# A change to a kernel

A Trainium2 kernel in raw Bass. Each change is traced through the code before it is run; then its result is given, and at the end why.

## The inputs

From the reference program:

~~~python
kernel_name = 'mk_conv_preact_d4_conv_nhwc768_r4_5d7ad4'
~~~

The reference program's inputs, by name, type and shape:

~~~text
x: float32 [8, 32, 32, 192]
L0_conv_w_qkv: float32 [192, 576]
L0_conv_b_qkv: float32 [576]
L0_conv_w_proj: float32 [192, 192]
L0_conv_b_proj: float32 [192]
L0_conv_rel_pos_h: float32 [63, 16]
L0_conv_rel_pos_w: float32 [63, 16]
L1_conv_registers: float32 [16, 192]
L1_conv_qkv_w: float32 [576, 192]
L1_conv_qkv_b: float32 [576]
L1_conv_out_w: float32 [192, 192]
L1_conv_out_b: float32 [192]
L2_conv_qkv_w: float32 [576, 192]
L2_conv_qkv_b: float32 [576]
L2_conv_proj_w: float32 [192, 192]
L2_conv_proj_b: float32 [192]
L2_conv_rel_pos_h: float32 [63, 16]
L2_conv_rel_pos_w: float32 [63, 16]
L3_conv_sin: float32 [32, 32, 16]
L3_conv_cos: float32 [32, 32, 16]
L3_conv_mask: float32 [12, 1024, 1024]
L3_conv_wq: float32 [192, 192]
L3_conv_bq: float32 [192]
L3_conv_wk: float32 [192, 192]
L3_conv_bk: float32 [192]
L3_conv_wv: float32 [192, 192]
L3_conv_bv: float32 [192]
L3_conv_lepe_w: float32 [5, 5, 1, 192]
L3_conv_lepe_b: float32 [192]
L3_conv_wo: float32 [192, 192]
L3_conv_bo: float32 [192]
~~~

## The kernel

This version passes the check below. Parts that the changes do not touch are left out, as marked.

~~~python
from contextlib import ExitStack
import numpy as np
import concourse.bass as bass
from concourse import mybir
ALU = mybir.AluOpType
ACT = mybir.ActivationFunctionType
AX = mybir.AxisListType
F32, BF16 = mybir.dt.float32, mybir.dt.bfloat16
P = 128
IMAGES, SIDE, CHANNELS, HEADS = 8, 32, 192, 12
TOKENS = SIDE * SIDE
DIM = CHANNELS // HEADS
GROUPS = 3
G = HEADS // GROUPS
HALF = CHANNELS // 2
CHUNKS = TOKENS // P
TILES = CHUNKS * G
Q = 32
BANK = 512
SCALE = float(DIM) ** -0.5
# ... lines 21 to 28 left out
def alone(eng):
    eng.nop(nofuse=True)
def need(eng, sem, value, solo=False):
    if isinstance(value, int) and value <= 0:
        return
    eng.wait_ge(sem, value)
    if solo:
        alone(eng)
def images(eng, body):
    body(0, 0, False)
    body(1, 1, False)
    with eng.Fori(1, IMAGES // 2 - 1) as p:
        body(2 * p, 0, False)
        body(2 * p + 1, 1, False)
    body(IMAGES - 2, 0, False)
    body(IMAGES - 1, 1, True)
def normalise_block(nc, sems, name, x_in, xn_out, stream_out, bias, gavg, lepe=None):
    with ExitStack() as ctx:
        def sb(n, shape):
            return ctx.enter_context(nc.sbuf_tensor(f"{name}_{n}", shape, F32))
        def sem(n):
            return sems.enter_context(nc.semaphore(f"{name}_{n}"))
        X2 = sb("x", [HALF, 2, 2, TOKENS])
        XN2 = sb("xn", [HALF, 2, 2, TOKENS])
        ST2 = sb("stream", [HALF, 2, 2, TOKENS])
# ... lines 54 to 78 left out
            wv_sb = sb("wv", [HALF, 2, CHANNELS])
            bv_sb = sb("bv", [HALF, 2])
            lw_sb = sb("lw", [HALF, 2, TAPS * TAPS])
            lb_sb = sb("lb", [HALF, 2])
            wo_sb = sb("wo", [HALF, 2, CHANNELS])
# ... lines 84 to 93 left out
        block = ctx.enter_context(nc.Block())
# ... lines 95 to 207 left out
        def _(act):
            act.wait_ge(loaded_c, 16 * consts)
            if lepe:
                act.wait_ge(pad_set, 1)
            def image(b, slot, last):
                X, ST = X2[:, slot], ST2[:, slot]
                act.wait_ge(loaded_x, 16 * b + 16)
                alone(act)
                need(act, stored_st, 16 * (b - 1), solo=True)
                nc.scalar.activation(ST[:, 0, :], X[:, 0, :], ACT.Identity, bias=bias_sb[:, 0:1])
                nc.scalar.activation(ST[:, 1, :], X[:, 1, :], ACT.Identity, bias=bias_sb[:, 1:2]).then_inc(st_ready, 1)
                if lepe:
                    act.wait_ge(v_ready, b + 1)
                    for m in range(2):
                        nc.scalar.activation(VP[:, m, 2:2 + SIDE, 2:2 + SIDE],
                                             ps_v[0:HALF, 2 * m:2 * m + 2, :].rearrange("p a (y x) -> p (a y) x", x=SIDE),
                                             ACT.Identity, bias=bv_sb[:, m:m + 1]).then_inc(v_padded, 1)
            images(act, image)
        @block.gpsimd
        def _(pool):
            nc.gpsimd.memset(power[:], -0.5).then_inc(powered, 1)
            pool.wait_ge(powered, 1)
            with pool.Fori(0, IMAGES) as b:
                pool.wait_ge(power_set, b + 1)
                nc.gpsimd.tensor_tensor(rstd[:], var[:], power[:], ALU.pow).then_inc(powered, 1)
def attend_block(nc, sems, name, kind, xn, stream, w, ident):
    rel, window, rotary = kind == "rel", kind == "window", kind == "rotary"
# ... lines 235 to 237 left out
    SLOTS = 4 if window else 2
    PROBS = 2 if rotary else 4
    PTSLOTS = 5 if rotary else 8
    UNITS = GROUPS * IMAGES
    YS = 1 if rotary else 2
    LAG = 0 if rotary else 1
    WIDTHS = [BANK, BANK] + ([P] if window else [])
    PIECES = len(WIDTHS)
    STARTS = [BANK * i for i in range(PIECES)]
    with ExitStack() as ctx:
        def sb(n, shape, dt=F32):
            return ctx.enter_context(nc.sbuf_tensor(f"{name}_{n}", shape, dt))
        def sem(n):
            return sems.enter_context(nc.semaphore(f"{name}_{n}"))
        S = ctx.enter_context(nc.psum_tensor(f"{name}_S", [P, SLOTS, KEYS], F32))
        PT = ctx.enter_context(nc.psum_tensor(f"{name}_PT", [P, 2, BANK], F32))
        O = ctx.enter_context(nc.psum_tensor(f"{name}_O", [P, BANK], F32))
        M = ctx.enter_context(nc.psum_tensor(f"{name}_M", [P, BANK], F32))
        ident_sb = sb("ident", [P, P])
        wo_sb = sb("wo", [P, CHANNELS])
        wv_sb = sb("wv", [HALF, 2, G * DIM])
        bv_sb = sb("bv", [G * DIM, 1])
        XTOK = BANK if rotary else KTOK
        X = sb("X", [HALF, 2, XTOK])
        PTS = sb("PTS", [P, PTSLOTS, KEYS])
        OSB = sb("OSB", [P, BANK])
        Y = sb("Y", [HALF, YS, BANK])
        VT = OSB[0:G * DIM, :] if rotary else sb("VT", [G * DIM, BANK])[:]
        V = sb("V", [P, 2, VC, G, DIM])
        PROB = sb("PROB", [P, PROBS, KEYS])
        nmax = sb("nmax", [P, 4])
        sums = sb("sums", [P, TILES])
        inverse = sb("inverse", [P, TILES // 2])
        KK = sb("KK", [P if rel else DIM * len(PAIRS), 2, G, KTOK], BF16)
        if rel:
# ... lines 273 to 275 left out
            QC = sb("QC", [DIM, G, TOKENS])
            RHW = sb("RHW", [2 * Q, G, TOKENS])
            RP = sb("RP", [2 * Q, PARTS, G, TOKENS], BF16)
            tab_h = sb("tab_h", [DIM, 2 * SIDE - 1])
            tab_w = sb("tab_w", [DIM, 2 * SIDE - 1])
        else:
            QQ = sb("QQ", [DIM * len(PAIRS), G, TOKENS], BF16)
        whole = sb("whole", [P, BANK])
        inverse_wide = (whole if rotary else sb("inverse_wide", [P, BANK]))[:].rearrange("p (t x) -> p t x", x=Q)
# ... lines 285 to 299 left out
        NW = len(weights)
# ... lines 301 to 308 left out
        consts_loaded = sem("consts_loaded")
        loaded = sem("loaded")
# ... lines 311 to 322 left out
        SPLIT_STEPS, REL_STEPS = 4, 3 * G if rel else 0
        UNIT_STEPS = SPLIT_STEPS * PIECES + REL_STEPS
# ... lines 325 to 328 left out
        s_ready = sem("s_ready")
        max_done = sem("max_done")
        exp_done = sem("exp_done")
        turned = sem("turned")
        evac_dve, evac_act = sem("evac_dve"), sem("evac_act")
        pv_done = sem("pv_done")
        o_out = sem("o_out")
        wo_loaded = sem("wo_loaded")
        y_stored = [sem(f"y_stored{s}") for s in range(YS)]
# ... lines 338 to 340 left out
        LOADS = NW + (3 if rotary else 1)
# ... lines 342 to 355 left out
        jobs = []
        def job(step, pe, dve=(), act=()):
            jobs.append((step, pe, list(dve), list(act)))
        def project(w_sb, rows, half):
            def run(n, par):
                cols = slice(STARTS[half], STARTS[half] + WIDTHS[half])
                if rotary:
                    cols = slice(0, BANK)
                    if half == 1:
                        nc.tensor.wait_ge(loaded_more, 16 * 3 * (n + 1))
                        alone(nc.tensor)
                for k in range(2):
                    last = nc.tensor.matmul(M[0:rows, 0:cols.stop - cols.start], w_sb[:, k, :], X[:, k, cols],
                                            start=k == 0, stop=k == 1)
                return last
            return run
# ... lines 372 to 401 left out
                    lambda par: nc.vector.tensor_scalar(whole[:], M[:], weights["bqk"][:, 0:1], None, ALU.add)])
# ... lines 403 to 462 left out
        TAIL_AT = {22: (0, 0), 24: (0, 1), 26: (0, 2)}
        TAIL_AFTER = {3: (1, 0), 4: (1, 1), 6: (1, 2)}
# ... lines 465 to 472 left out
        block = ctx.enter_context(nc.Block())
# ... lines 474 to 596 left out
            def unit(hg, b):
                n = hg * IMAGES + b + 2
                store_outputs(hg, b, 0)
                if rel:
                    split_pieces(n)
                    store_outputs(hg, b, 1)
                    split_relative(n)
                else:
                    store_outputs(hg, b, 1)
                    split_pieces(n)
# ... lines 607 to 629 left out
        def _(pe):
            def scores(u, par, tiles):
# ... lines 632 to 651 left out
                for one in todo:
                    for out_, q_, k_, *ends in one:
                        start, stop = ends or (True, True)
                        last = nc.tensor.matmul(out_, q_, k_, start=start, stop=stop)
                    last.then_inc(s_ready, 1)
            def turn(u, t):
                T = TILES * u + t
                pe.wait_ge(exp_done, T + 1)
                for h in range(TURNS):
# ... lines 661 to 666 left out
                    for j in range(4):
                        k = BANK * h + P * j
                        last = nc.tensor.transpose(PT[:, bank, P * j:P * j + P], PROB[:, t % PROBS, k:k + P], ident_sb[:])
                    last.then_inc(turned, 1)
            def output(u, par, c):
# ... lines 672 to 679 left out
                for i, (vj, j) in enumerate(blocks):
                    for g in range(G):
                        last = nc.tensor.matmul(O[Q * g:Q * g + DIM, P * (c % 4):P * (c % 4) + P], V[:, par, vj, g, :],
# ... lines 683 to 692 left out
            def tail(n, half, which, before):
                before()
                if which == 0:
                    pe.wait_ge(tail_dve, 4 * n + 2 * half + 1)
                    alone(pe)
                    for cc in range(4):
                        last = nc.tensor.matmul(M[:, P * cc:P * cc + P],
                                                inverse_wide[:, G * cc:G * cc + G, :].rearrange("p g x -> p (g x)"),
                                                ident_sb[:], start=True, stop=True)
                else:
# ... lines 703 to 707 left out
                    last = nc.tensor.matmul(M[0:HALF, :], wo_sb[:, m * HALF:(m + 1) * HALF],
                                            OSB[:], start=True, stop=True)
                last.then_inc(tail_ready, 1)
            def prologue():
                pe.wait_ge(consts_loaded, 16 * len(const))
                pe.wait_ge(w_scaled, PREPARED)
                for j in range(NJ):
                    prep(0, 0, j, (lambda j=j: prep_out(pe, 0, j - 1)) if j else (lambda: None))
            def body(u, par, first, last):
# ... lines 717 to 728 left out
                for t in range(TILES):
# ... lines 730 to 739 left out
                    if t in TAIL_AFTER and not first:
                        half, which = TAIL_AFTER[t]
# ... lines 742 to 747 left out
                    if t in TAIL_AT:
                        half, which = TAIL_AT[t]
                        tail(u, half, which, before)
                        before = lambda half=half, which=which: tail_out(pe, u, half, which)
            def epilogue():
                n = UNITS - 1
                output(n, 1, CHUNKS - 1)
                before = lambda: tail_out(pe, n, 0, 2)
                for half, which in TAIL_AFTER.values():
                    tail(n, half, which, before)
                    before = lambda half=half, which=which: tail_out(pe, n, half, which)
            pairs(pe, prologue, body, epilogue)
        @block.vector
        def _(eng):
            def scale_k(n):
                eng.wait_ge(loaded, 16 * LOADS * (n + 1))
                for ap in scaled:
                    last = nc.vector.tensor_scalar(ap, ap, SCALE, None, ALU.mult)
                last.then_inc(w_scaled, 1)
            def prep(n, par, j):
# ... lines 768 to 770 left out
                done = sum(count_dve[:j])
                for f in jobs[j][2]:
                    if f == "wait":
                        eng.wait_ge(prep_dve, PD * n + done)
# ... lines 775 to 780 left out
            def invert(n, half, split_before=0):
# ... lines 782 to 784 left out
                nc.vector.reciprocal(inverse[:], sums[:, 16 * half:16 * half + 16]).then_inc(inverted, 1)
# ... lines 786 to 788 left out
            def tail(n, half, which):
                if which:
                    return
                eng.wait_ge(o_out, 2 * n + half + 1)
                eng.wait_ge(tail_ready, 6 * n + 3 * half + 1)
                nc.vector.tensor_tensor(OSB[:], M[:], OSB[:], ALU.mult).then_inc(tail_dve, 1)
            def row_max(u, t):
                c, g = divmod(t, G)
                T = TILES * u + t
                eng.wait_ge(s_ready, T + 1)
                if rel:
                    nc.vector.tensor_reduce(nmax[:, t % 4:t % 4 + 1], S[:, t % SLOTS, :], AX.X, ALU.max,
                                            negate=True).then_inc(max_done, 1)
                    return
                need(eng, turned, TURNS * (T - PROBS + 1))
                if window:
                    add = mask_sb[:, 0 if c == 0 else 2 if c == CHUNKS - 1 else 1, :]
                else:
                    add = mask_sb[:, g, c, :]
                    if g == 0 and c % (CHUNKS // 2) == 0:
                        eng.wait_ge(mask_loaded[c // (CHUNKS // 2)], MASKS * (u + 1))
# ... lines 810 to 813 left out
            def evacuate(u, par, t):
# ... lines 815 to 817 left out
                eng.wait_ge(turned, TURNS * (TILES * u + t) + 1)
                if g == 0 or (rotary and g == 1):
                    pts_free(eng, u, par, t)
                nc.vector.tensor_copy(PTS[:, pts_slot(par, t), 0:BANK], PT[:, 0, :]).then_inc(evac_dve, 1)
            def prologue():
                nc.vector.memset(O[:], 0.0).then_inc(w_scaled, 1)
                eng.wait_ge(consts_loaded, 16 * len(const))
                if rel:
                    nc.vector.tensor_copy(KREL[:], PROB[:, 1, :]).then_inc(w_scaled, 1)
                    for p in range(2):
                        for g in range(G):
                            nc.vector.tensor_copy(KK[96:P, p, g, :], PROB[96:P, 0, :]).then_inc(w_scaled, 1)
                scale_k(0)
                for j in range(NJ):
                    prep(0, 0, j)
            def body(u, par, first, last):
# ... lines 834 to 854 left out
            def epilogue():
                n = UNITS - 1
                invert(n, 1)
                tail(n, 1, 0)
            pairs(eng, prologue, body, epilogue)
        @block.scalar
        def _(act):
# ... lines 862 to 867 left out
            def tail(n, half, which):
                if not which:
                    return
                k = 2 * half + which - 1
                act.wait_ge(tail_ready, 6 * n + 3 * half + which + 1)
                need(act, y_stored[k % YS], 16 * (4 // YS * n + k // YS))
                nc.scalar.copy(Y[:, k % YS, :], M[0:HALF, :]).then_inc(tail_act, 1)
            def exponential(u, t):
                T = TILES * u + t
                act.wait_ge(max_done, T + 1)
                if rel:
                    need(act, turned, TURNS * (T - PROBS + 1))
                src = S[:, t % SLOTS, :] if rel else PROB[:, t % PROBS, :]
                nc.scalar.activation(PROB[:, t % PROBS, :], src, ACT.Exp, bias=nmax[:, t % 4:t % 4 + 1],
                                     scale=1.0 if rel else -1.0, accum_out=sums[:, t:t + 1]).then_inc(exp_done, 1)
            def evacuate(u, par, t):
# ... lines 884 to 886 left out
                act.wait_ge(turned, TURNS * (TILES * u + t + 1))
# ... lines 888 to 890 left out
                nc.scalar.copy(PTS[:, pts_slot(par, t), k0:k0 + BANK], PT[:, 1, :]).then_inc(evac_act, 1)
            def outputs(u, half):
                act.wait_ge(pv_done, CHUNKS * u + 4 * half + 4)
                nc.scalar.copy(OSB[:], O[:]).then_inc(o_out, 1)
            def prologue():
                for j in range(NJ):
                    prep(0, 0, j)
            def body(u, par, first, last):
                exponential(u, 0)
                for t in range(TILES):
                    if t + 1 < TILES:
                        exponential(u, t + 1)
                    if t == 2 and not first:
                        outputs(u - 1, 1)
                    if t - 1 in TAIL_AFTER and not first:
                        tail(u - 1, *TAIL_AFTER[t - 1])
                    if t - 1 in job_at and not last:
                        prep(u + 1, 1 - par, job_at[t - 1])
                    if t - 1 in TAIL_AT:
                        tail(u, *TAIL_AT[t - 1])
                    if t == (20 if rotary else 18):
                        outputs(u, 0)
                    evacuate(u, par, t)
            def epilogue():
                n = UNITS - 1
                outputs(n, 1)
# ... lines 917 to 922 stand in the diff
    xn = scratch("xn_scratch")
    streams = [scratch(f"stream{i}") for i in range(3)] + [out]
    x = a["x"]
    sems = ExitStack()
    for i, kind in enumerate(("rel", "window", "rel", "rotary")):
        pre = f"L{i}_"
# ... lines 929 to 935 stand in the diff
    return w.reshape(2, HALF, -1).transpose(1, 0, 2)
def _by_group(w):
    return _halves(w).reshape(HALF, 2, GROUPS, G * DIM).transpose(2, 0, 1, 3)
def _spread_heads(w):
    z = np.zeros(w.shape[:-1] + (G, Q), w.dtype)
    z[..., 0:DIM] = w.reshape(w.shape[:-1] + (G, DIM))
    return z.reshape(w.shape[:-1] + (P,))
def _turn_pairs(w):
    return w.reshape(w.shape[:-1] + (-1, 2))[..., ::-1].reshape(w.shape)
def _layouts(inp):
    f = np.float32
    a = {}
    a["x"] = inp["x"].reshape(IMAGES, TOKENS, 2, HALF).transpose(0, 3, 2, 1)
    a["ident"] = np.eye(P, dtype=f)
# ... lines 950 to 955 left out
    wo = {0: inp["L0_conv_w_proj"], 1: inp["L1_conv_out_w"].T, 2: inp["L2_conv_proj_w"].T, 3: inp["L3_conv_wo"].T}
    bo = {0: inp["L0_conv_b_proj"], 1: inp["L1_conv_out_b"], 2: inp["L2_conv_proj_b"], 3: inp["L3_conv_bo"]}
    for i in range(4):
        if i == 3:
            (wq, wk, wv), (bq, bk, bv) = qkv[3], bias[3]
        else:
            wq, wk, wv = (qkv[i][:, n * CHANNELS:(n + 1) * CHANNELS] for n in range(3))
            bq, bk, bv = (bias[i][n * CHANNELS:(n + 1) * CHANNELS] for n in range(3))
        def by(b):
            return b.reshape(GROUPS, G * DIM)
        p = f"L{i}_"
        a[p + "wv"], a[p + "bv"] = _by_group(wv), by(bv)[:, :, None]
        a[p + "wo"] = _spread_heads(wo[i].T.reshape(CHANNELS, GROUPS, G * DIM).transpose(1, 0, 2)).transpose(0, 2, 1)
        a[p + "bo"] = bo[i].reshape(2, HALF).T
        if i in (0, 2):
            a[p + "wqk"] = np.concatenate([_by_group(wq), _by_group(wk)], axis=-1)
# ... lines 972 to 983 stand in the diff
                    a[p + "w" + n] = np.concatenate([_by_group(turned(wq)), _by_group(turned(wk))], axis=-1)
                    a[p + "b" + n] = np.concatenate([by(turned(bq)), by(turned(bk))], axis=-1)[:, :, None]
        if i == 1:
            regs = np.zeros((CHANNELS, P), f)
            regs[:, 0:REGS] = inp["L1_conv_registers"].T
            a[p + "regs"] = _halves(regs)
            mask = np.full((P, 3, KEYS_W), -1e30, f)
            for n, c, k0 in ((0, 0, 0), (1, 1, 0), (2, CHUNKS - 1, CHUNKS - 3)):
                q, k = P * c + np.arange(P), P * k0 + np.arange(3 * P)
                ok = np.ones((P, 3 * P), bool)
                for qi, ki in ((q // SIDE, k // SIDE), (q % SIDE, k % SIDE)):
                    start = np.clip(qi - WINDOW // 2, 0, SIDE - WINDOW)[:, None]
                    ok &= (ki[None, :] >= start) & (ki[None, :] < start + WINDOW)
                mask[:, n, 0:3 * P][ok] = 0
# ... lines 998 to 1020 left out
~~~

## The check

Each version is built for the chip and then run in the instruction-level simulator with its race detector on. The run must end, and the outputs must be finite and agree with the reference within bounds. A version can fail by a data race, a semaphore race, a deadlock, NaN or inf, wrong values, a read of memory that it has not written, or a refusal by the build. The simulator fills memory that was never written with NaN and refuses most reads of bytes that still belong to an earlier tile.

## Change 1, to the kernel above

~~~diff
--- before.py
+++ after.py
@@ -917,6 +917,562 @@
                 tail(n, 1, 1)
                 tail(n, 1, 2)
             pairs(act, prologue, body, epilogue)
+def attend_rel(nc, sems, name, xn, stream, w, ident):
+    UNITS = GROUPS * IMAGES
+    STEPS = 2 * CHUNKS
+    RING, PRING = 3, 4
+    AHEAD = 12
+    JOBS = {1: ("sel1", "qk0"), 2: ("inv1", "qk1"), 3: ("v",), 4: ("nm1", "wo10"), 5: ("wo11",), 6: ("rel0",),
+            8: ("rel1",), 9: ("sel0", "rel2"), 10: ("rel3",), 11: ("inv0",), 12: ("nm0", "wo00"), 13: ("wo01",)}
+    ORDER = [n for s in range(STEPS) for n in
+             [("st", s, pr, sd) for pr in range(2) for sd in range(2)] + list(JOBS.get(s, ()))]
+    AT = {n: i for i, n in enumerate(ORDER)}
+    BY_DVE = ("sel0", "sel1", "inv0", "inv1", "qk0", "qk1", "v")
+    TAIL1 = {"sel1", "inv1", "wo10", "wo11"}
+    MADE = {"qk0", "qk1", "rel0", "rel1", "rel2", "rel3"}
+    SKIP = {0: TAIL1, UNITS - 2: MADE, UNITS - 1: MADE | {"v", "nm0"}, UNITS: set(ORDER) - TAIL1}
+    START = [("qk0", 0), ("qk1", 0)] + [(f"rel{r}", 0) for r in range(4)] + [("qk0", 1), ("qk1", 1), ("v", 0)] + [
+        (f"rel{r}", 1) for r in range(4)] + [("nm0", 0)]
+    assert len(ORDER) % RING == 0
+    def kind(n):
+        return "dve" if n in BY_DVE else "act"
+    def tally(names, k):
+        return sum(k in ("pe", kind(n)) for n in names)
+    def used(u):
+        skip = SKIP.get(u, ()) if isinstance(u, int) else ()
+        return [n for n in ORDER if n not in skip]
+    def base(u, k):
+        started = tally([n for n, _ in START], k)
+        if isinstance(u, int) and u == 0:
+            return started
+        if isinstance(u, int) and u >= UNITS - 1:
+            return base(u - 1, k) + tally(used(u - 1), k)
+        return tally(ORDER, k) * u + started - tally(TAIL1, k)
+    def upto(u, n, k):
+        mine = used(u)
+        return base(u, k) + tally(mine[:mine.index(n) + 1], k)
+    def begun(n, v, k):
+        return tally([m for m, _ in START[:START.index((n, v)) + 1]], k)
+    def slot(n):
+        return AT[n] % RING
+    with ExitStack() as ctx:
+        def sb(n, shape):
+            return ctx.enter_context(nc.sbuf_tensor(f"{name}_{n}", shape, F32))
+        def sem(n):
+            return sems.enter_context(nc.semaphore(f"{name}_{n}"))
+        S = ctx.enter_context(nc.psum_tensor(f"{name}_S", [P, 2, 2, BANK], F32))
+        T = ctx.enter_context(nc.psum_tensor(f"{name}_T", [P, RING, BANK], F32))
+        O = ctx.enter_context(nc.psum_tensor(f"{name}_O", [P, BANK], F32))
+        QX = sb("QX", [P, 2, 2, 2, TOKENS])
+        KX = sb("KX", [P, 2, 2, TOKENS])
+        PROB = sb("PROB", [P, PRING, G, BANK])
+        V = sb("V", [P, 2, CHUNKS, G, 2 * DIM])
+        X = sb("X", [HALF, 2, 2, TOKENS])
+        whole = sb("whole", [P, 2, TOKENS])
+        QC = sb("QC", [DIM, G, TOKENS])
+        RL = sb("RL", [P, 4, BANK])
+        RF = sb("RF", [P, G, BANK])
+        OSB = sb("OSB", [P, BANK])
+        Y = sb("Y", [HALF, 2, BANK])
+        nmp = sb("nmp", [P, 2, 4, G, 2])
+        nm = sb("nm", [P, 2, 4, G])
+        MR = sb("MR", [G, 2, BANK])
+        inverse = sb("inverse", [P, 4 * G])
+        inverse_wide = sb("inverse_wide", [P, BANK])
+        ident_sb = sb("ident", [P, P])
+        tab_h = sb("tab_h", [DIM, 2 * SIDE - 1])
+        tab_w = sb("tab_w", [DIM, SIDE, SIDE])
+        tab_d = sb("tab_d", [DIM, SIDE, SIDE])
+        factor = sb("factor", [P, 1])
+        wqk_sb = sb("wqk", [HALF, 2, 2, P])
+        bqk_sb = sb("bqk", [P, 2, 1])
+        wv_sb = sb("wv", [HALF, 2, 2, G * DIM])
+        bv_sb = sb("bv", [P, 2, G * DIM])
+        wo_sb = sb("wo", [P, CHANNELS])
+        consts_loaded = sem("consts_loaded")
+        set_up = sem("set_up")
+        loaded = sem("loaded")
+        qc_moved = sem("qc_moved")
+        k_moved = sem("k_moved")
+        rows_moved = [sem(f"rows{h}_moved") for h in range(2)]
+        nm_moved = sem("nm_moved")
+        t_ready = sem("t_ready")
+        t_dve, t_act = sem("t_dve"), sem("t_act")
+        s_ready, s_done = sem("s_ready"), sem("s_done")
+        nm_ready = sem("nm_ready")
+        pv_done = sem("pv_done")
+        o_out = sem("o_out")
+        permuted = sem("permuted")
+        widened = sem("widened")
+        wo_loaded = sem("wo_loaded")
+        y_stored = [sem(f"y{s}_stored") for s in range(2)]
+        out_of = {"act": t_act, "dve": t_dve}
+        LOADS, ROWS = 16 * 5, 16 * 12
+        CONSTS = 16 * 5
+        SETUP = 3
+        def images(eng, body):
+            for hg in range(GROUPS):
+                first = 4 if hg == 0 else 0
+                for b in range(first):
+                    body(hg, b, b % 2)
+                with eng.Fori(first // 2, IMAGES // 2) as p:
+                    for par in range(2):
+                        body(hg, 2 * p + par, par)
+        block = ctx.enter_context(nc.Block())
+        @block.sync
+        def _(sp):
+            sp.dma_start(ident_sb[:], ident).then_inc(consts_loaded, 16)
+            sp.dma_start(tab_h[:], w["tab_h"]).then_inc(consts_loaded, 16)
+            sp.dma_start(tab_w[:], w["tab_w"]).then_inc(consts_loaded, 16)
+            for sd in range(2):
+                sp.dma_start(KX[64 * sd:64 * sd + 64].rearrange("p a b t -> p (a b) t"),
+                             w["ones"].unsqueeze(1).to_broadcast([64, 4, TOKENS])).then_inc(consts_loaded, 16)
+            def load(hg, b, par):
+                sp.dma_start(X[:, par], xn[b]).then_inc(loaded, 16)
+                sp.dma_start(wqk_sb[:, par], w["wqk"][hg]).then_inc(loaded, 16)
+                sp.dma_start(bqk_sb[:, par], w["bqk"][hg]).then_inc(loaded, 16)
+                sp.dma_start(wv_sb[:, par], w["wv"][hg]).then_inc(loaded, 16)
+                sp.dma_start(bv_sb[:, par], w["bvb"][hg]).then_inc(loaded, 16)
+            def lines(v, par, ready):
+                sp.wait_ge(t_dve, ready)
+                alone(sp)
+                for g in range(G):
+                    sp.dma_start(QC[:, g], whole[DIM * g:DIM * g + DIM, par]).then_inc(qc_moved, 16)
+            def maxima(u, par, qh, ready):
+                sp.wait_ge(t_act, ready)
+                alone(sp)
+                for g in range(G):
+                    row, cols = 64 * (g % 2) + 63, slice(qh * BANK, (qh + 1) * BANK)
+                    sp.dma_start(QX[row:row + 1, par, g // 2, :, cols],
+                                 MR[g:g + 1, qh].unsqueeze(1).to_broadcast([1, 2, BANK])).then_inc(nm_moved, 16)
+            def rows(v, par, half):
+                cols = slice(half * BANK, (half + 1) * BANK)
+                for sd in range(2):
+                    for j in range(2):
+                        sp.dma_start(QX[64 * sd:64 * sd + 16, par, :, j, cols],
+                                     RF[64 * half + 16 * j:64 * half + 16 * j + 16, sd:G:2]).then_inc(rows_moved[half], 16)
+                    for pr in range(2):
+                        sp.dma_start(QX[64 * sd + 32:64 * sd + 64, par, pr, :, cols],
+                                     RF[64 * half + 32:64 * half + 64, 2 * pr + sd].unsqueeze(1).to_broadcast([32, 2, BANK])
+                                     ).then_inc(rows_moved[half], 16)
+                    for pr in range(2):
+                        g = 2 * pr + sd
+                        sp.dma_start(QX[64 * sd + 16:64 * sd + 32, par, pr, :, cols],
+                                     whole[DIM * g:DIM * g + DIM, par, cols].unsqueeze(1).to_broadcast([DIM, 2, BANK])
+                                     ).then_inc(rows_moved[half], 16)
+            def keys(v, par):
+                for g in range(G):
+                    at = 64 * (g % 2) + 16
+                    sp.dma_start(KX[at:at + DIM, par, g // 2], whole[64 + DIM * g:64 + DIM * g + DIM, par]
+                                 ).then_inc(k_moved, 16)
+            def section(n, par, bring):
+                v, u = n - 1, n - 3
+                fixed = isinstance(n, int)
+                made, early, turned = not fixed or n <= UNITS, fixed and n <= 2, not fixed or 2 < n < UNITS + 2
+                if made:
+                    lines(v, 1 - par, begun("qk1", v, "dve") if early else upto(u, "qk1", "dve"))
+                if not early:
+                    maxima(u, 1 - par, 1, upto(u, "nm1", "act"))
+                if bring:
+                    if early:
+                        need(sp, t_dve, begun("v", 0, "dve") if n == 2 else 0)
+                    else:
+                        sp.wait_ge(t_dve, upto(u, "v", "dve"))
+                    alone(sp)
+                    bring()
+                if early and n == 2:
+                    maxima(0, 0, 0, begun("nm0", 0, "act"))
+                elif turned:
+                    maxima(n - 2, par, 0, upto(u, "nm0", "act"))
+                if made:
+                    sp.wait_ge(permuted, 16 * (v + 1))
+                    alone(sp)
+                    if not early:
+                        sp.wait_ge(t_ready, upto(u, ("st", CHUNKS - 1, 1, 1), "pe"))
+                    alone(sp)
+                    rows(v, 1 - par, 0)
+                    if not early:
+                        sp.wait_ge(t_ready, upto(u, ("st", STEPS - 1, 1, 1), "pe"))
+                        alone(sp)
+                    keys(v, 1 - par)
+                    rows(v, 1 - par, 1)
+            def image(hg, b, par):
+                n = hg * IMAGES + b
+                if isinstance(n, int) and n == 0:
+                    load(0, 0, 0)
+                else:
+                    section(n, par, lambda: load(hg, b, par))
+            images(sp, image)
+            for n in range(UNITS, UNITS + 3):
+                section(n, n % 2, None)
+        @block.gpsimd
+        def _(pool):
+            def permute(v, r, ready):
+                pool.wait_ge(t_act, ready)
+                if r == 0:
+                    for half in range(2):
+                        need(pool, rows_moved[half], ROWS * v)
+                alone(pool)
+                for quad in range(4):
+                    lines = slice(32 * quad, 32 * quad + 32)
+                    if quad % 2 == 0:
+                        src = RL[lines, r].rearrange("p (i g x) -> p i g x", g=G, x=SIDE)
+                        dst = RF[lines].rearrange("p g (i x) -> p i g x", x=SIDE)[:, 4 * r:4 * r + 4]
+                    else:
+                        src = RL[lines, r].rearrange("p (x g y) -> p x g y", g=G, y=16)
+                        dst = RF[lines].rearrange("p g (y x) -> p x g y", x=SIDE)[:, 8 * r:8 * r + 8]
+                    nc.gpsimd.tensor_copy(dst, src).then_inc(permuted, 1)
+            def widen(ready):
+                pool.wait_ge(t_dve, ready)
+                alone(pool)
+                nc.gpsimd.tensor_copy(inverse_wide[:].rearrange("p (t x) -> p t x", x=Q),
+                                      inverse[:].unsqueeze(2).to_broadcast([P, 4 * G, Q])).then_inc(widened, 1)
+            def store(b, half, ready):
+                for m in range(2):
+                    pool.wait_ge(t_act, ready[m])
+                    alone(pool)
+                    pool.dma_start(stream[b][:, m, half * BANK:(half + 1) * BANK], Y[:, m],
+                                   accum_op=ALU.add).then_inc(y_stored[m], 16)
+            def unit(hg, b, more):
+                u = hg * IMAGES + b
+                need(pool, t_ready, upto(u, "wo11", "pe") if not isinstance(u, int) or u else 0, solo=True)
+                pool.dma_start(wo_sb[:], w["wo"][hg]).then_inc(wo_loaded, 16)
+                if more:
+                    for r in range(2):
+                        permute(u + 2, r, upto(u, f"rel{r}", "act"))
+                widen(upto(u, "sel0", "dve"))
+                if more:
+                    for r in range(2, 4):
+                        permute(u + 2, r, upto(u, f"rel{r}", "act"))
+                store(b, 0, [upto(u, f"wo0{m}", "act") for m in range(2)])
+                widen(upto(u + 1, "sel1", "dve"))
+                store(b, 1, [upto(u + 1, f"wo1{m}", "act") for m in range(2)])
+            for v in range(2):
+                for r in range(4):
+                    permute(v, r, begun(f"rel{r}", v, "act"))
+            for hg in range(GROUPS):
+                last = hg == GROUPS - 1
+                if hg == 0:
+                    unit(0, 0, True)
+                with pool.Fori(int(hg == 0), IMAGES - 2 if last else IMAGES) as b:
+                    unit(hg, b, True)
+                if last:
+                    for b in range(IMAGES - 2, IMAGES):
+                        unit(hg, b, False)
+            for done in y_stored:
+                pool.wait_ge(done, 16 * 2 * UNITS)
+        def bodies(eng, prologue, body, epilogue):
+            prologue()
+            body(0, 0)
+            body(1, 1)
+            with eng.Fori(1, UNITS // 2 - 1) as p:
+                body(2 * p, 0)
+                body(2 * p + 1, 1)
+            body(UNITS - 2, 0)
+            body(UNITS - 1, 1)
+            epilogue()
+        def is_last(u):
+            return isinstance(u, int) and u == UNITS - 1
+        def maxed(u, par, s):
+            if s < STEPS - AHEAD:
+                return u, par, s + AHEAD
+            return u + 1, 1 - par, s - (STEPS - AHEAD)
+        @block.tensor
+        def _(pe):
+            def free(u, *names):
+                waits = {}
+                for n in names:
+                    mine = used(u)
+                    i = AT[n] - RING
+                    while i >= 0 and ORDER[i] not in mine:
+                        i -= RING
+                    if i >= 0:
+                        k = kind(ORDER[i])
+                        waits[k] = upto(u, ORDER[i], k)
+                    elif isinstance(u, int) and u == 0:
+                        for k in ("act", "dve"):
+                            waits.setdefault(k, base(0, k))
+                    else:
+                        back = used(u - 1)
+                        i += len(ORDER)
+                        while ORDER[i] not in back:
+                            i -= RING
+                        k = kind(ORDER[i])
+                        if k not in waits:
+                            waits[k] = upto(u - 1, ORDER[i], k)
+                        else:
+                            waits[k] = upto(u - 1, ORDER[i], k)
+                for k, value in waits.items():
+                    pe.wait_ge(out_of[k], value)
+            def transposed(u, par, s, pr):
+                qh, kc = divmod(s, CHUNKS)
+                free(u, ("st", s, pr, 0), ("st", s, pr, 1))
+                if pr == 0 and kc == 0:
+                    pe.wait_ge(nm_moved, 64 * (2 * u + qh + 1))
+                alone(pe)
+                for sd in range(2):
+                    lines = slice(64 * sd, 64 * sd + 64)
+                    nc.tensor.matmul(T[:, slot(("st", s, pr, sd))], KX[lines, par, pr, P * kc:P * kc + P],
+                                     QX[lines, par, pr, kc // 4, qh * BANK:(qh + 1) * BANK],
+                                     start=True, stop=True).then_inc(t_ready, 1)
+            def straight(w_, par, m, pr):
+                c, kh = divmod(m, 2)
+                need(pe, s_done, 32 * w_ + 2 * m + pr - 1)
+                if pr == 0 and m == 0:
+                    pe.wait_ge(k_moved, 64 * (w_ + 1))
+                if pr == 0 and m % 8 == 0:
+                    pe.wait_ge(rows_moved[m // 8], ROWS * (w_ + 1))
+                alone(pe)
+                for sd in range(2):
+                    lines = slice(64 * sd, 64 * sd + 64)
+                    nc.tensor.matmul(S[:, pr, sd], QX[lines, par, pr, kh, P * c:P * c + P],
+                                     KX[lines, par, pr, kh * BANK:(kh + 1) * BANK],
+                                     start=True, stop=True).then_inc(s_ready, 1)
+            def values(u, par, s):
+                qh, kc = divmod(s, CHUNKS)
+                pe.wait_ge(t_act, upto(u, ("st", s, 1, 1), "act"))
+                if kc == 0:
+                    need(pe, o_out, 2 * u + qh)
+                alone(pe)
+                for g in range(G):
+                    last = nc.tensor.matmul(O[Q * g:Q * g + Q], V[:, par, kc, g], PROB[:, s % PRING, g],
+                                            start=kc == 0, stop=kc == CHUNKS - 1)
+                last.then_inc(pv_done, 1)
+            def project(v, par, half, to):
+                pe.wait_ge(loaded, LOADS * (v + 1))
+                alone(pe)
+                for k in range(2):
+                    last = nc.tensor.matmul(T[:, to], wqk_sb[:, par, k], X[:, par, k, half * BANK:(half + 1) * BANK],
+                                            start=k == 0, stop=k == 1)
+                last.then_inc(t_ready, 1)
+            def project_v(par, to):
+                alone(pe)
+                for kc in range(CHUNKS):
+                    for k in range(2):
+                        last = nc.tensor.matmul(T[:, to, 64 * kc:64 * kc + 64], X[:, par, k, P * kc:P * kc + P],
+                                                wv_sb[:, par, k], start=k == 0, stop=k == 1)
+                last.then_inc(t_ready, 1)
+            def relative(v, r, to):
+                pe.wait_ge(qc_moved, 64 * (v + 1))
+                alone(pe)
+                for a in range(8):
+                    for half in range(2):
+                        x = 8 * r + a
+                        at = 64 * half
+                        last = nc.tensor.matmul(T[at + 32:at + 64, to, 64 * a:64 * a + 64], tab_d[:, x],
+                                                QC[:, :, half * BANK + x:(half + 1) * BANK:SIDE], start=True, stop=True)
+                        if a < 4:
+                            i = 16 * half + 4 * r + a
+                            nc.tensor.matmul(T[at:at + 32, to, P * a:P * a + P],
+                                             tab_h[:, SIDE - 1 - i:2 * SIDE - 1 - i],
+                                             QC[:, :, SIDE * i:SIDE * i + SIDE], start=True, stop=True)
+                last.then_inc(t_ready, 1)
+            def turn_max(u, qh, to):
+                pe.wait_ge(nm_ready, 2 * u + qh + 1)
+                alone(pe)
+                for c in range(4):
+                    last = nc.tensor.matmul(T[0:G, to, P * c:P * c + P], nm[:, qh, c], ident_sb[:], start=True, stop=True)
+                last.then_inc(t_ready, 1)
+            def tail(u, half, which, to, ready):
+                if which == "sel":
+                    pe.wait_ge(o_out, 2 * u + half + 1)
+                    alone(pe)
+                    for c in range(4):
+                        last = nc.tensor.matmul(T[:, to, G * c:G * c + G], OSB[:, P * c:P * c + P],
+                                                ident_sb[:, DIM:P:Q], start=True, stop=True)
+                elif which == "inv":
+                    pe.wait_ge(widened, 2 * u + half + 1)
+                    alone(pe)
+                    for c in range(4):
+                        last = nc.tensor.matmul(T[:, to, P * c:P * c + P], inverse_wide[:, P * c:P * c + P], ident_sb[:],
+                                                start=True, stop=True)
+                else:
+                    m = int(which[2])
+                    if m == 0:
+                        pe.wait_ge(t_dve, ready)
+                        pe.wait_ge(wo_loaded, 16 * (u + 1))
+                    alone(pe)
+                    last = nc.tensor.matmul(T[0:HALF, to], wo_sb[:, m * HALF:(m + 1) * HALF], OSB[:], start=True, stop=True)
+                last.then_inc(t_ready, 1)
+            def job(u, par, n):
+                if n not in used(u):
+                    return
+                free(u, n)
+                to = slot(n)
+                if n[:2] == "qk":
+                    project(u + 2, par, int(n[2]), to)
+                elif n == "v":
+                    project_v(1 - par, to)
+                elif n[:3] == "rel":
+                    relative(u + 2, int(n[3]), to)
+                elif n == "nm1":
+                    turn_max(u, 1, to)
+                elif n == "nm0":
+                    turn_max(u + 1, 0, to)
+                else:
+                    half = int(n[-2] if n[:2] == "wo" else n[-1])
+                    which = "wo" + n[-1] if n[:2] == "wo" else n[:3]
+                    tail(u - half, half, which, to, upto(u, f"inv{half}", "dve") if which == "wo0" else None)
+            def prologue():
+                pe.wait_ge(consts_loaded, CONSTS)
+                pe.wait_ge(set_up, SETUP)
+                alone(pe)
+                for i, (n, v) in enumerate(START):
+                    to = (i + 1) % RING
+                    if i >= RING:
+                        back = START[i - RING]
+                        pe.wait_ge(out_of[kind(back[0])], begun(*back, kind(back[0])))
+                    if n == "nm0":
+                        for m in range(8):
+                            for pr in range(2):
+                                straight(0, 0, m, pr)
+                        turn_max(0, 0, to)
+                    elif n == "v":
+                        project_v(0, to)
+                    elif n[:2] == "qk":
+                        project(v, v, int(n[2]), to)
+                    else:
+                        relative(v, int(n[3]), to)
+                for m in range(8, AHEAD):
+                    for pr in range(2):
+                        straight(0, 0, m, pr)
+            def body(u, par):
+                for s in range(STEPS):
+                    w_, wpar, m = maxed(u, par, s)
+                    for pr in range(2):
+                        transposed(u, par, s, pr)
+                        if not (is_last(u) and s >= STEPS - AHEAD):
+                            straight(w_, wpar, m, pr)
+                    if s:
+                        values(u, par, s - 1)
+                    elif not isinstance(u, int) or u:
+                        values(u - 1, 1 - par, STEPS - 1)
+                    for n in JOBS.get(s, ()):
+                        job(u, par, n)
+            def epilogue():
+                values(UNITS - 1, 1, STEPS - 1)
+                for n in ("sel1", "inv1", "wo10", "wo11"):
+                    job(UNITS, 0, n)
+            bodies(pe, prologue, body, epilogue)
+        @block.vector
+        def _(eng):
+            def row_max(w_, m, pr):
+                c, kh = divmod(m, 2)
+                qh, c = divmod(c, 4)
+                eng.wait_ge(s_ready, 64 * w_ + 4 * m + 2 * pr + 2)
+                nc.vector.tensor_reduce(nmp[:, qh, c, 2 * pr:2 * pr + 2, kh], S[:, pr], AX.X, ALU.max).then_inc(s_done, 1)
+            def combine(w_, qh):
+                eng.wait_ge(s_done, 32 * w_ + 16 * (qh + 1))
+                nc.vector.tensor_reduce(nm[:, qh], nmp[:, qh], AX.X, ALU.max, negate=True).then_inc(nm_ready, 1)
+            def take(n, to, ready, v, par, tail):
+                eng.wait_ge(t_ready, ready)
+                if n[:2] == "qk":
+                    half = int(n[2])
+                    alone(eng)
+                    ins = nc.vector.tensor_scalar(whole[:, par, half * BANK:(half + 1) * BANK], T[:, to],
+                                                  bqk_sb[:, par, 0:1], factor[:, 0:1], ALU.add, ALU.mult)
+                elif n == "v":
+                    need(eng, pv_done, STEPS * (v - 1))
+                    alone(eng)
+                    ins = nc.vector.tensor_tensor(
+                        V[:, par, :, :, 0:DIM], T[:, to].rearrange("p (c g d) -> p c g d", g=G, d=DIM),
+                        bv_sb[:, par].rearrange("p (g d) -> p g d", d=DIM).unsqueeze(1).to_broadcast([P, CHUNKS, G, DIM]),
+                        ALU.add)
+                elif n[:3] == "sel":
+                    need(eng, widened, tail, solo=True)
+                    ins = nc.vector.reciprocal(inverse[:], T[:, to, 0:4 * G])
+                else:
+                    alone(eng)
+                    ins = nc.vector.tensor_tensor(OSB[:], T[:, to], OSB[:], ALU.mult)
+                ins.then_inc(t_dve, 1)
+            def prologue():
+                nc.vector.memset(factor[0:64], 1.0)
+                nc.vector.memset(factor[64:P], SCALE).then_inc(set_up, 1)
+                nc.vector.memset(V[:, :, :, :, DIM:2 * DIM], 1.0).then_inc(set_up, 1)
+                eng.wait_ge(consts_loaded, CONSTS)
+                nc.vector.tensor_tensor(tab_d[:], tab_w[:], tab_w[:, :, SIDE - 1:SIDE].to_broadcast([DIM, SIDE, SIDE]),
+                                        ALU.subtract).then_inc(set_up, 1)
+                eng.wait_ge(set_up, SETUP)
+                alone(eng)
+                for i, (n, v) in enumerate(START):
+                    if n == "nm0":
+                        for m in range(8):
+                            for pr in range(2):
+                                row_max(0, m, pr)
+                        combine(0, 0)
+                    elif kind(n) == "dve":
+                        take(n, (i + 1) % RING, begun(n, v, "pe"), v, v, 0)
+                for m in range(8, AHEAD):
+                    for pr in range(2):
+                        row_max(0, m, pr)
+            def jobs(u, par, names):
+                for n in names:
+                    if n in used(u) and kind(n) == "dve":
+                        tail = 2 * u + (0 if n[-1] == "0" else -1)
+                        v, vpar = (u + 1, 1 - par) if n == "v" else (u + 2, par)
+                        take(n, slot(n), upto(u, n, "pe"), v, vpar, tail)
+            def body(u, par):
+                for s in range(STEPS):
+                    w_, _, m = maxed(u, par, s)
+                    if not (is_last(u) and s >= STEPS - AHEAD):
+                        for pr in range(2):
+                            row_max(w_, m, pr)
+                        if m % 8 == 7:
+                            combine(w_, m // 8)
+                    jobs(u, par, JOBS.get(s, ()))
+            def epilogue():
+                jobs(UNITS, 0, ("sel1", "inv1"))
+            bodies(eng, prologue, body, epilogue)
+        @block.scalar
+        def _(act):
+            def exponential(u, s, pr, sd):
+                act.wait_ge(t_ready, upto(u, ("st", s, pr, sd), "pe"))
+                if pr == 0 and sd == 0:
+                    need(act, pv_done, STEPS * u + s - PRING + 1, solo=True)
+                nc.scalar.activation(PROB[:, s % PRING, 2 * pr + sd], T[:, slot(("st", s, pr, sd))], ACT.Exp
+                                     ).then_inc(t_act, 1)
+            def outputs(u, half):
+                act.wait_ge(pv_done, STEPS * u + CHUNKS * (half + 1))
+                if half:
+                    act.wait_ge(t_ready, upto(u, "wo01", "pe"))
+                elif not isinstance(u, int) or u:
+                    act.wait_ge(t_ready, upto(u, "wo11", "pe"))
+                alone(act)
+                nc.scalar.copy(OSB[:], O[:]).then_inc(o_out, 1)
+            def take(n, to, ready, v, stores):
+                act.wait_ge(t_ready, ready)
+                if n[:3] == "rel":
+                    need(act, permuted, 16 * v, solo=True)
+                    ins = nc.scalar.copy(RL[:, int(n[3])], T[:, to])
+                elif n[:2] == "nm":
+                    ins = nc.scalar.copy(MR[:, int(n[2])], T[0:G, to])
+                else:
+                    m = int(n[3])
+                    need(act, y_stored[m], 16 * stores, solo=True)
+                    ins = nc.scalar.copy(Y[:, m], T[0:HALF, to])
+                ins.then_inc(t_act, 1)
+            def prologue():
+                for i, (n, v) in enumerate(START):
+                    if kind(n) == "act":
+                        take(n, (i + 1) % RING, begun(n, v, "pe"), v, 0)
+            def jobs(u, names):
+                for n in names:
+                    if n in used(u) and kind(n) == "act":
+                        take(n, slot(n), upto(u, n, "pe"), u + 2, 2 * u - (n[:3] == "wo1"))
+            def body(u, par):
+                for s in range(STEPS):
+                    for pr in range(2):
+                        for sd in range(2):
+                            exponential(u, s, pr, sd)
+                    if s == 0 and (not isinstance(u, int) or u):
+                        outputs(u - 1, 1)
+                    if s == CHUNKS:
+                        outputs(u, 0)
+                    jobs(u, JOBS.get(s, ()))
+            def epilogue():
+                outputs(UNITS - 1, 1)
+                jobs(UNITS, ("wo10", "wo11"))
+            bodies(act, prologue, body, epilogue)
 def program(nc, a, out):
     def scratch(n):
         return nc.dram_tensor(n, (IMAGES, HALF, 2, TOKENS), F32).ap()
@@ -929,7 +1485,10 @@
         w = {n[3:]: ap for n, ap in a.items() if n.startswith(pre)}
         lepe = {"wv": w["wv_all"], "bv": w["bv_all"], "lw": w["lw"], "lb": w["lb"], "wo": w["wo_all"]} if i == 3 else None
         normalise_block(nc, sems, f"n{i}", x, xn, streams[i], w["bo"], a["gavg"], lepe)
-        attend_block(nc, sems, f"a{i}", kind, xn, streams[i], w, a["ident"])
+        if kind == "rel":
+            attend_rel(nc, sems, f"a{i}", xn, streams[i], w, a["ident"])
+        else:
+            attend_block(nc, sems, f"a{i}", kind, xn, streams[i], w, a["ident"])
         x = streams[i]
     sems.close()
 def _halves(w):
@@ -972,12 +1531,13 @@
             a[p + "bqk"] = np.concatenate([by(bq), by(bk)], axis=-1)[:, :, None]
             rh = inp[f"L{i}_conv_rel_pos_h"][::-1].T
             rw = inp[f"L{i}_conv_rel_pos_w"][::-1].T
-            a[p + "tab_h"], a[p + "tab_w"] = rh, rw
+            a[p + "tab_h"] = rh
+            a[p + "tab_w"] = np.stack([rw[:, SIDE - 1 - x:2 * SIDE - 1 - x] for x in range(SIDE)], axis=1)
+            a[p + "bvb"] = np.broadcast_to(by(bv)[:, None, :], (GROUPS, P, G * DIM))
             key, line = np.arange(TOKENS)[None, :], np.arange(Q)[:, None]
-            by_row, by_col = (key // SIDE == line).astype(f), (key % SIDE == line).astype(f)
-            a[p + "ones"] = np.concatenate([np.zeros((96, TOKENS), f),
-                                            (key // SIDE % DIM == line % DIM).astype(f)])
-            a[p + "ones_rel"] = np.concatenate([by_col, by_col, by_col, by_row])
+            a[p + "ones"] = np.concatenate([(key // SIDE % DIM == line[0:DIM]).astype(f), np.zeros((DIM, TOKENS), f),
+                                            (key % SIDE == line).astype(f)])
+            a[p + "ones"][63] = 1.0
         else:
             for n, turned in (("qk", lambda t: t), ("qkr", _turn_pairs)):
                 if n == "qk" or i == 3:
~~~

### Trace

1. Hunks.
- Hunk 1 adds `attend_rel`. PSUM: `S` (4 banks), `T` (3), `O` (1). SBUF: `QX`, `KX`, `PROB`, `V`, `X`, `whole`, `QC`, `RL`, `RF`, `OSB`, `Y`, `MR`, tables, weights. New semaphores: `t_ready`, `t_dve`, `t_act`, `permuted`, `nm_moved`, `loaded`, `y_stored` and others.
- Hunk 2 sends layers 0 and 2 to `attend_rel`.
- Hunk 3 reshapes `tab_w` to [16,32,32], adds `bvb`, makes `ones` [64,1024] and removes `ones_rel`.

2. Space. PSUM is 4+3+1 = 8 banks. SBUF per partition in KiB: QX 32, KX 16, PROB 32, V 8, X 16, whole 8, QC 16, RL 8, RF 8, OSB 2, Y 4, MR 4, inverse_wide 2, tab_w 4, tab_d 4, wqk 2, wv 1, the rest about 2.5. The total is near 170, under 208.

3. Counts. `ORDER` has 64 + 17 = 81 names, and 81 % 3 = 0. DVE takes 7 per unit, ACT 74. `START` has 14: DVE 5, ACT 9. base(0,dve) = 5. Unit 0 skips `sel1` and `inv1`, so it does 5, and base(1,dve) = 7+5−2 = 10 agrees. For ACT, 9+72 = 81 = 74+9−2. For PE, 14+77 = 91 = 81+14−4.

4. Operands. `straight` and `transposed` take both operands at partition 0 or 64, and each `sd` writes its own bank. `relative` writes `T` at partitions 0, 32, 64, 96 and `values` writes `O` at 32·g, all legal column tiles. `relative` has `start=True` throughout with no accumulation. The `qk` pointer scalars are both fp32. The GpSimd copies touch SBUF only and stay within a 32-partition group. `accum_op` DMAs are issued from GpSimd.

5. Does the `T` ring free both slots? Step 0 slots are 0,1,2,0. For pair (pr,0),(pr,1) the predecessors are three places back. Same-kind predecessors leave the later value in `waits[k]`. For pr=1, s=0: AT 2 gives i=−1, the last name of u−1 (ACT); AT 3 gives i=0 of unit u, which overwrites with the larger value. Mixed kinds yield both waits. In the prologue the slot is (i+1)%3 with a wait on `START[i-3]`, and unit 0 waits base(0) for both engines. Closed by `free`.

6. Is `QX` row 63 read unwritten? `straight` reads all 64 rows, including 63, before `maxima`. `rows` writes 0:16, 16:32 and 32:64, and row 63 comes from `RF` row 63, which is `tab_d[:, x, 31]` = tab_w − tab_w = 0. `straight` waits `rows_moved` ≥ 192·(w+1), and `rows` issues 2·(2+2+2) = 12 DMAs. `KX` is filled by `ones` and `keys`. Subtracting the column-31 term is constant per query and cancels in the softmax, and `ones[63] = 1` carries −max.

7. `maxima` overwriting row 63 after `straight` read it. `turn_max` waits `nm_ready`, which follows `s_done` 32w+16(qh+1), which follows those matmuls; SP waits the ACT copy. Ordered through the chain.

8. `nm_moved`. Issue order on SP: section 2 gives maxima(0,0,0), total 64. Section 3 (u=0) gives maxima(0,qh 1), total 128, then maxima(1,qh 0), total 192. PE waits 64·(2u+qh+1): 128 at s=8 of unit 0, 192 at s=0 of unit 1. Can the third batch fill the 128? It is issued after ACT `nm0` at step 12, which follows PE's wait at step 8. The fourth follows `nm1` at step 4 of unit 1, after the wait at step 0. No overlap.

9. `loaded`. load(1) comes in section 1: `need(sp, t_dve, 0)` is skipped, but `lines(0)` before it waits begun("qk1",0,dve) = 2, which follows PE's wait for 80. load(2) waits begun("v",0) = 5, after PE's wait for 160. load(n) waits upto(n−3,"v"), after the `qk` waits for n−1. load(n) overwrites `X[:, par]` of unit n−2, whose `project_v` is job "v" of unit n−3, the same wait. Closed.

10. `permuted` and `RL` in the prologue. ACT `take` for `rel r` of v waits `permuted` ≥ 16·v. For v=0 there is no wait; for v=1 it waits 16. Pool increments once per quad, 4 per `permute`, 16 per v. Pool's permute(1,0) waits `rows_moved` 192, which needs SP's rows(0), which waits `permuted` 16. No cycle. One engine increments by 1 in order.

11. `qc_moved` and `QC`. lines(1) in section 2 waits only begun("qk1",1,dve) = 4 and overwrites `QC`, read by relative(0,r). In `START`, rel0..3 of v=0 precede ("qk0",1) on PE, matmuls complete in program order, and DVE took `qk1` after `t_ready`. In steady state lines(u+2) waits `qk1` of unit u, after the rel jobs of u−1 on PE. Ordered.

12. `whole`. DVE writes `whole[:, par]` for v=u+2 at step 1 of unit u. Its earlier readers are lines, rows and keys of v=u. PE waited `k_moved` and `rows_moved[0]` for w=u at m=0, and `rows_moved[1]` at m=8 (step 12 of u−1), before `qk0`. Closed through `t_ready`.

13. `rows` and `keys` overwriting `QX` and `KX`. Section n, u=n−3, v=n−1, parity 1−par is that of u. rows half 0 waits the last qh-0 `st` of u; keys and half 1 wait the last `st` of u. `straight` reads for unit u ended at step 3. Is straight(u+2) waiting in time? Its m=0 falls at step 4 of u+1, after the `keys` and half 0 DMAs, and its m=8 at step 12, after half 1. SP's section n+1 begins after, needing only `qk1` of u+1. No cycle.

14. Deadlock between Pool and the tail. In unit u Pool does permute r=0 (needs rows(u+1), issued at the end of u−1), then `widen` after `sel0` (step 9), then permute 2,3 (steps 9, 10). PE `inv0` at step 11 waits `widened` 2u+1. `sel0` waits `o_out` 2u+1 from ACT at step 8, which needs `pv_done` 16u+8 from values(7), issued at PE step 8. `values(u,8)` at step 9 waits `o_out` 2u+1. `outputs(u-1,1)` waits `wo01` of u−1, and `outputs(u,0)` waits `wo11` of u, both earlier. DVE `sel` waits `widened` 2u or 2u−1, both reachable.

15. `wo_sb`. Reload for u waits `wo11` of u, the last use for u−1. `wo10` in unit u+1 waits 16·(u+1); the next load follows `wo11`. Closed.

16. `MR[:, qh]`. ACT overwrites it with no direct wait. `nm1` of u+1 follows PE's `nm_moved` wait at step 8 of u, so the chain through `t_ready` orders it. `nm0` likewise follows step 0.

17. Same-engine DVE hazards. `row_max` rewrites `nmp[:, qh]` after `combine` read it, with no wait on `nm_ready`; it waits only `s_ready`. For qh 0: combine(u+1,0) at step 11, PE waits `nm_ready` at step 12, and the rewrite comes at step 4 of the next unit. For qh 1: combine at step 3, `nm1` at step 4, rewrite at step 12. Both close through PE. `combine` rewriting `nm` follows `turn_max` via later `s_ready`. `S[:, pr]` reuse waits `s_done` 32w+2m+pr−1, the previous reduce of the same pr.

18. `inverse_wide` is rewritten by `widen` after the next `sel`, which follows `inv` on PE. `V` for v waits `pv_done` 16(v−1) = 16u, covering unit u−1 of that parity. `y_stored` waits 2u or 2u−1 stores, one in flight each. Accumulates into the same `stream` bytes are eight units apart, chained through those waits. `factor[0:64]` precedes the incremented memset on the in-order DVE queue, with `set_up` waited before use.

19. Values. The `rel` height rows for query row i give 32 key rows, split by `j` into 16-row halves matching `key//32 % 16` with `kc // 4`. `O` rows 32g+16.. hold the sums, picked by `ident_sb[:, 16:128:32]`; `wo` is zero there.

20. Forecast. No certain fault was found. The riskiest accesses are the unsignalled `factor[0:64]` memset, closed by `eng.wait_ge(set_up, SETUP)`, and `MR` and `nmp` reuse, closed by chains through PE. Build limits on the strided operands remain a risk. A pass is the likeliest outcome.

Verdict before the run: it passes the check (chance of passing: 57 in 100).

### Result

The version failed with a data race.

~~~text
PsumBankConflict: PSUM bank conflict (core 0): PE WRITE(a0_T) and the earlier Activation READ(a0_T) both use PSUM bank 5, partitions 0-31, and nothing orders them: the earlier instruction is Activation instruction #33 and engine PE is only synchronized with Activation instructions through #32.
Prior Instruction I-6373 : ACT Activation wait:S[a0_t_ready]>=22 out=[dt.float32@a0_PROB_set+3584:[[8192, 128], [1, 512]]] in=[dt.float32@a0_T_set+512:[[1536, 128], [1, 512]], 0, 1, 0] func=ActivationFunctionType.Exp  update:S[a0_t_act]++1
Current Instruction I-2167 :  PE Matmult out=[dt.float32@a0_T_set+512:[[1536, 128], [1, 512]]] in=[dt.float32@a0_QX_set:[[8192, 64], [1, 512]], dt.float32@a0_KX_set+256:[[4096, 64], [1, 128]]] start_tensor_calc=True stop_tensor_calc=True tile_size=(64, 128) tile_position=(0, 0)  update:S[a0_t_ready]++1
~~~

## Trying a fix

The message names two users of slot 1 of `a0_T`: the activation waiting for `t_ready` 22 is ("st",1,1,1) of unit 0, `AT` 7, and the matmul with `a0_KX_set+256` is ("st",2,0,0), `AT` 10. In `free`, `AT` 10 finds predecessor 7 and puts 9+8 = 17 in `waits["act"]`. `AT` 11 finds 8, `sel1`, which unit 0 skips, so it steps back to 5; the assignment `waits[k] = upto(u, ORDER[i], k)` overwrites 17 by 15. Job `qk0` earlier waited for 16, hence #32 against #33. Step 5 took the later name's value as larger; skipping breaks that. The same happens at `AT` 16/17 (skipped `inv1`) and, in the last unit, at 68/69 (skipped `nm0`). A repair must keep the larger count per engine, in both branches. Skips occur only in integer units; with a loop variable the positions rise.

~~~diff
--- before.py
+++ after.py
@@ -1189,5 +1189,6 @@
                     if i >= 0:
                         k = kind(ORDER[i])
-                        waits[k] = upto(u, ORDER[i], k)
+                        value = upto(u, ORDER[i], k)
+                        waits[k] = max(value, waits.get(k, 0)) if isinstance(u, int) else value
                     elif isinstance(u, int) and u == 0:
                         for k in ("act", "dve"):
@@ -1199,8 +1200,6 @@
                             i -= RING
                         k = kind(ORDER[i])
-                        if k not in waits:
-                            waits[k] = upto(u - 1, ORDER[i], k)
-                        else:
-                            waits[k] = upto(u - 1, ORDER[i], k)
+                        value = upto(u - 1, ORDER[i], k)
+                        waits[k] = max(value, waits.get(k, 0)) if isinstance(u, int) else value
                 for k, value in waits.items():
                     pe.wait_ge(out_of[k], value)
~~~

For `AT` 10 and 11 the wait becomes 17, so the activation has read slot 1 before the matmul writes it; 16/17 and 68/69 close likewise. Every kept count belongs to an earlier use of the ring, so no deadlock is added. In integer units `upto` gives integers, so `max` is legal, and the loops keep their waits. No memory or semaphore is added. The remaining risk is a second fault, in the reuse chains or the values, that this early race hid. Chance of passing: 72 in 100.

The patched version failed with a data race.

~~~text
RaceCondition: Serialization hazard (Pool instruction with Q7 core 0 reading SBUF partitions 32-47 then Pool instruction with Q7 core 2 reading SBUF partitions 32-47): the earlier instruction is Pool instruction #60 and engine Pool is only synchronized with Pool instructions through #53 when the current instruction issues; two Q7 cores both reading, or both writing, the same 16 SBUF partitions at the same time can corrupt data and hang the Pool engine (seen on trn2 hardware). Make the Pool engine wait for the earlier instruction's completion before it issues the current one.
Earlier instruction:
I-1354 :  PL TensorCopy out=[dt.float32@a0_RF_set+65544:[[2048, 32], [1, 8], [32, 64]]] in=[dt.float32@a0_RL_set+66048:[[2048, 32], [1, 512]]]  update:S[a0_permuted]++1
Current instruction:
[cut]
~~~

### A second try, on top of the first

The first try cured its fault: the PSUM conflict is gone and one that it hid now shows. The earlier copy, at `a0_RF_set+65544` and `a0_RL_set+66048`, is quad 1 of `permute` with r 1: 32·2048+8 and 65536+512. It starts at partition 32, so core 0 has 32-47. The current instruction is cut; core 2 on 32-47 means a start at partition 0 and more than one quad, which is `widen`, next on Pool with all 128 partitions. `widen` waits only for `t_dve`, which says nothing of Pool #60. The reverse is open too: `permute` after `widen` never waits for `widened`. Each change of shape needs the other's count: `permuted` 16u+40 and 16u+48 before the two `widen` calls, `widened` 2v-4 and 2v-3 before r 0 and 2. Copies of one shape keep their cores.

~~~diff
--- before.py
+++ after.py
@@ -1110,4 +1110,6 @@
             def permute(v, r, ready):
                 pool.wait_ge(t_act, ready)
+                if r % 2 == 0:
+                    need(pool, widened, 2 * v - 4 + r // 2)
                 if r == 0:
                     for half in range(2):
@@ -1123,6 +1125,7 @@
                         dst = RF[lines].rearrange("p g (y x) -> p x g y", x=SIDE)[:, 8 * r:8 * r + 8]
                     nc.gpsimd.tensor_copy(dst, src).then_inc(permuted, 1)
-            def widen(ready):
+            def widen(ready, copies):
                 pool.wait_ge(t_dve, ready)
+                need(pool, permuted, copies)
                 alone(pool)
                 nc.gpsimd.tensor_copy(inverse_wide[:].rearrange("p (t x) -> p t x", x=Q),
@@ -1141,10 +1144,10 @@
                     for r in range(2):
                         permute(u + 2, r, upto(u, f"rel{r}", "act"))
-                widen(upto(u, "sel0", "dve"))
+                widen(upto(u, "sel0", "dve"), 16 * u + 40 if more else 0)
                 if more:
                     for r in range(2, 4):
                         permute(u + 2, r, upto(u, f"rel{r}", "act"))
                 store(b, 0, [upto(u, f"wo0{m}", "act") for m in range(2)])
-                widen(upto(u + 1, "sel1", "dve"))
+                widen(upto(u + 1, "sel1", "dve"), 16 * u + 48 if more else 0)
                 store(b, 1, [upto(u + 1, f"wo1{m}", "act") for m in range(2)])
             for v in range(2):
~~~

The prologue makes 32 copies and each unit with `more` 16, eight before either `widen`, so 16u+40 and 16u+48 are exact; `widened` stands at 2u and 2u+1 before r 0 and 2, with v = u+2. In the prologue 2v-4+r//2 is at most -1, so `need` skips it. The last two units make no copies and follow a `widen` that waited for 384. Pool waits only for its own earlier work, so no deadlock comes in. A further hidden race or wrong values remains the risk. Chance of passing: 70 in 100.

The patched version passed the check.

The passing run bears out the `max` in `free` and the Pool waits together, and they cure both faults; no hunk was tested alone, and the patched version was not run on a chip. "The reverse is open too" holds only for r 2 and r 3. Before r 0, `inv1` on PE waits for `widened`, and `rel0` reaches Pool through `t_act`, so that wait adds nothing. The first try's "in both branches" also asks for too much: in the branch that looks back into `u - 1`, no call meets a skipped name that makes the later count the smaller, so `max` changes nothing there.

## Why change 1 failed

For slot reuse the Trainium skill, "PSUM — Partial Sum Buffer", decides: two engines in one bank and quadrant at once raise a collision error, and colliding readers mostly get wrong data. Overwriting scores before they are read is also wrong. A chip would be harmed whenever the two overlap (not run). In the middle units `sel1` is in use and a DVE name, so both waits survive there.

For Pool the Trainium skill, "GPSIMD Engine Reference", gives the rule: an instruction's completion gates only what waits on its semaphore, and a core starts the next instruction when its own share is done. Cores are counted from the operand's start partition, so a quad that starts above partition 0 and a full-width copy give the same 16 partitions to different cores, a real hazard on trn2.

Neither place had protection to lose: `free`, `permute` and `widen` are all new with the change.

The trace in hindsight. Step 5 went wrong: "Same-kind predecessors leave the later value in `waits[k]`." It assumed that predecessors are always "three places back" and tested only s=0 and the prologue boundary. Step 3 had already noted that unit 0 skips `sel1` and `inv1`, but used that only for counts. "Closed by `free`" is therefore false for unit 0 and for the last unit.

Step 4 went wrong too: the GpSimd copies do not all "stay within a 32-partition group". `widen` covers all 128 partitions. Step 14 then listed `permute`, `widen` and `permute` in order for deadlock, without asking which core serves which partitions.

Step 20's forecast of a pass rested on both and ranked the wrong accesses as riskiest.

To carry over. Where one helper merges the slot-free waits of several writes into one value per semaphore, check that it keeps the latest predecessor. Run it by hand for the units that skip names, at every pair with a skipped predecessor: in the last unit the first such pair, `AT` 12/13, is harmless and 68/69 is not. Where Pool compute instructions with different start partitions follow one another, map each to its cores, and look for a completion wait, direct or through other engines, wherever different cores meet on the same 16 partitions.
